# A change to a kernel

A Trainium2 kernel in raw Bass. Each change is traced through the code before it is run; then its result is given, and at the end why.

## The inputs

From the reference program:

~~~python
kernel_name = 'mk_perceiver_d1_seqx_r8_b6b185'
~~~

The reference program's inputs, by name, type and shape:

~~~text
x: float32 [16, 32, 512]
ctx_4096: float32 [16, 512, 512]
L0_xattn_W_lin1: float32 [64, 256]
L0_xattn_b_lin1: float32 [64]
L0_xattn_W_lin2: float32 [64, 256]
L0_xattn_b_lin2: float32 [64]
L0_xattn_W_conv1: float32 [32, 64]
L0_xattn_W_conv2: float32 [64, 64]
L0_xattn_W_conv3: float32 [32, 128]
L0_attn_norm_w: float32 [512]
L0_attn_in_proj_w: float32 [18560, 512]
L0_attn_conv_w: float32 [10240, 4]
L0_attn_conv_b: float32 [10240]
L0_attn_dt_bias: float32 [128]
L0_attn_A_log: float32 [128]
L0_attn_Dp: float32 [128]
L0_attn_gnorm_w: float32 [8192]
L0_attn_out_proj_w: float32 [512, 8192]
L0_ffn_w1q: float32 [1376, 128]
L0_ffn_a1: float32 [2, 512]
L0_ffn_b1: float32 [1376, 2]
L0_ffn_w3q: float32 [1376, 128]
L0_ffn_a3: float32 [2, 512]
L0_ffn_b3: float32 [1376, 2]
L0_ffn_w2q: float32 [512, 344]
L0_ffn_a2: float32 [2, 1376]
L0_ffn_b2: float32 [512, 2]
~~~

## The kernel

This version passes the check below. Parts that the changes do not touch are left out, as marked.

~~~python
from contextlib import ExitStack
import concourse.bass as bass
from concourse import mybir
F32 = mybir.dt.float32
F16 = mybir.dt.float16
BF16 = mybir.dt.bfloat16
I32 = mybir.dt.int32
ALU = mybir.AluOpType
ACT = mybir.ActivationFunctionType
X = mybir.AxisListType.X
B, S, D = 16, 32, 512
N = D
C = S
NT = N // 128
M = 4
K = 10
# ... lines 17 to 19 left out
PTS = 3
# ... lines 21 to 25 left out
GC = 32 * SUBS
RES = 3
# ... lines 28 to 31 left out
HEADS, HD, GR, NST, TAPS = 128, 64, 8, 128, 4
INNER = HEADS * HD
TOK = B * S
TT = TOK // 128
DT = D // 128
CT_ = INNER // 128
# ... lines 38 to 46 left out
        def _(sp):
            for s in semaphores[0::5]:
                sp.sem_clear(s)
        @block.tensor
        def _(pe):
            for s in semaphores[1::5]:
                pe.sem_clear(s)
        @block.vector
        def _(dve):
            for s in semaphores[2::5]:
                dve.sem_clear(s)
        @block.gpsimd
        def _(pool):
            for s in semaphores[3::5]:
                pool.sem_clear(s)
        @block.scalar
        def _(act):
            for s in semaphores[4::5]:
                act.sem_clear(s)
def chain(eng, sem):
    count = [0]
    def link(ins, wait=True):
        count[0] += 1
        ins.then_inc(sem, 1)
        if wait:
            eng.wait_ge(sem, count[0])
        return ins
    link.count = count
    return link
def keys_and_ranks(nc, io, scratch, rank, weights, latn, fixed):
    with ExitStack() as ctx:
        def sb(name, shape, dt=F32):
            return ctx.enter_context(nc.sbuf_tensor(name, shape, dt))
        used = []
        def sem(name):
            used.append(ctx.enter_context(nc.semaphore(name)))
            return used[-1]
        PAIRS = [(t, t2) for t in range(NT) for t2 in range(t + 1, NT)]
# ... lines 85 to 91 stand in the diff
        bst = sb("bst", [128, 4, 6])
        mv = sb("mv", [128, 4, 2])
        sd = sb("sd", [128, 4])
        rstd = sb("rstd", [128, 4])
        rtmp = sb("rtmp", [128, 4])
        co = sb("co", [48, N])
        cv = sb("cv", [48, N])
        ci = sb("ci", [48, N], I32)
# ... lines 100 to 103 left out
        A = sb("A", [128, 4, 3, P64], I32)
# ... lines 105 to 113 left out
        ident = sb("ident_w", [128, 128])
# ... lines 115 to 117 left out
        eff = sb("eff", [128, 2, 2, C, M])
        both = sb("both", [128, 2, C])
        coarse = sb("high_w", [128, 2, C], F16)
        inv = sb("inv", [128, 2])
        sign = sb("sign", [128, NT, 2, N], F16)
        less = sb("less", [128, NT, N], F16)
        tally = sb("tally", [128, 3, B, NT])
        below = sb("below", [128, M * B, NT])
        ones = sb("ones_r", [128, 1], F16)
        units = sb("units", [128, 2])
# ... lines 128 to 133 stand in the diff
        fixed_in = sem("fixed_in")
        q_in = sem("q_in")
        q_ready = sem("q_ready")
        var_ready = sem("var_ready")
        sd_ready = sem("sd_ready")
        latn_ready = sem("latn_ready")
# ... lines 140 to 142 left out
        keys_in = [sem("morton_in"), sem("hilbert_in")]
        w_in = sem("w_in")
        folded = sem("folded")
        scaled = sem("scaled")
        turned = sem("w_turned")
# ... lines 148 to 150 left out
        morton_diff = sem("morton_diff")
        hilbert_diff = sem("hilbert_diff")
        signed = sem("signed")
# ... lines 154 to 167 stand in the diff
        def _(sp):
            def store_keys(curve):
                sp.dma_start(scratch["pk"][2 * curve:2 * curve + 2].rearrange("m r (p i) -> p (m r) i", p=128),
                             p16[:, 2 * curve:2 * curve + 2, :, :].rearrange("p m r i -> p (m r) i"))\
                    .then_inc(keys_stored[curve], 16)
            sp.dma_start(co[:, :], io["coords"]).then_inc(co_in, 16)
            sp.dma_start(units[:, :], io["units"]).then_inc(units_in, 16)
            sp.dma_start(lat[:, :, :], io["x"].rearrange("(t p) d -> p t d", p=128)).then_inc(lat_in, 16)
# ... lines 176 to 179 left out
                sp.dma_start(qin[:, k, :], ci[k * B:(k + 1) * B, :].rearrange("b (j i) -> b j i", i=P64)).then_inc(q_in, 16)
            sp.wait_ge(idx_in, 64)
            sp.wait_ge(keys_ready, 3)
# ... lines 183 to 198 stand in the diff
        @block.tensor
        def _(pe):
            pe.sem_inc(summed, NS)
            pe.wait_ge(w_in, 16 * 7)
            for l in range(2):
                raw = pw[:, l * (C + 129):(l + 1) * (C + 129)]
                for m in range(M):
                    nc.tensor.matmul(raw[:, 0:C], convT[:, l, :],
# ... lines 207 to 210 left out
            last.then_inc(folded, 1)
# ... lines 212 to 217 left out
            def consumed(s):
                pe.wait_ge(signed, seen(s, True))
                if shared(s // NS):
                    pe.wait_ge(counted, seen(s, False))
            def differences(s):
                (curve, b), i = divmod(s // NS, B), s % NS
                for t in TURNS[i]:
                    bank, c0 = at_column(t)
# ... lines 226 to 233 stand in the diff
                g = s // NS
                (curve, b), t = divmod(g, B), s % NS
# ... lines 236 to 250 stand in the diff
                    differences(s)
# ... lines 252 to 266 stand in the diff
                act.dma_start(lin[:, l, :], io["lin" + str(l + 1)]).then_inc(w_in, 16)
                act.dma_start(convT[:, l, :], io["convT" + str(l + 1)]).then_inc(w_in, 16)
                act.dma_start(blin[:, l:l + 1], io["blin" + str(l + 1)]).then_inc(w_in, 16)
            act.dma_start(ident[:, :], io["ident"]).then_inc(w_in, 16)
            act.wait_ge(units_in, 16)
            for i, tile in enumerate((mv_key, st_key)):
# ... lines 273 to 284 stand in the diff
                            act.wait_ge(morton_diff, b * (2 * NS) + (2 * i + m + 1))
# ... lines 286 to 308 stand in the diff
            v = nc.vector
            done = [0, 0]
            def each(op, wait=True):
                for e in range(2):
                    if wait:
                        dve.wait_ge(v_chain, done[e])
                    link(op(e), False)
                    done[e] = link.count[0]
            def pieces(c):
# ... lines 318 to 335 left out
                for row, unit in enumerate((32.0, 1.0 / 32.0, 1.0)):
                    v.tensor_scalar(p16[:, m, row, :], pf[:, c, row, :, :], unit, None, ALU.mult).then_inc(keys_ready, 1)
            v.memset(ones[:, :], 1.0).then_inc(ones_ready, 1)
# ... lines 339 to 352 left out
            for a, b in ((sh, dl), (sl, dh), (sl, dl)):
                link(v.tensor_tensor(t1, a, b, ALU.mult))
                link(v.tensor_tensor(e, e, t1, ALU.subtract))
            link(v.tensor_tensor(t1, e, r, ALU.mult))
            link(v.tensor_tensor(s, s, t1, ALU.add))
            link(v.tensor_scalar(cv[:, :], co[:, :], cmin, s, ALU.subtract, ALU.mult))
            link(v.tensor_copy(ci[:, :], cv[:, :]))
            link(v.tensor_tensor(cg[:, :], ci[:, :], cv[:, :], ALU.is_gt))
            link(v.tensor_tensor(cf[:, :], ci[:, :], cg[:, :], ALU.subtract))
            v.tensor_scalar(ci[:, :], cf[:, :], 0.0, float(2 ** BITS - 1), ALU.max, ALU.min).then_inc(q_ready, 1)
# ... lines 363 to 379 stand in the diff
                low = 2 ** bit - 1
                each(lambda e: v.tensor_scalar(pos[:, e, :, :], A[:, 2 + e, :, :], 31 - bit, 31,
                                               ALU.logical_shift_left, ALU.arith_shift_right))
                each(lambda e: v.scalar_tensor_tensor(ax(e, 0), pos[:, e, 0, :], low, ax(e, 0),
                                                      ALU.bitwise_and, ALU.bitwise_xor))
                for i in (1, 2):
                    each(lambda e: v.tensor_tensor(u[:, 0, e, :], ax(e, 0), ax(e, i), ALU.bitwise_xor), i == 1)
                    each(lambda e: v.scalar_tensor_tensor(u[:, 1, e, :], u[:, 0, e, :], low, pos[:, e, i, :],
# ... lines 388 to 394 left out
            for bit in range(BITS - 1, 0, -1):
# ... lines 396 to 398 left out
                if bit == BITS - 1:
                    each(lambda e: v.tensor_scalar(u[:, 0, e, :], u[:, w, e, :], 2 ** bit - 1, None, ALU.bitwise_and))
                else:
                    each(lambda e: v.scalar_tensor_tensor(u[:, 0, e, :], u[:, w, e, :], 2 ** bit - 1, u[:, 0, e, :],
                                                          ALU.bitwise_and, ALU.bitwise_xor))
            for k in range(3):
                each(lambda e: v.tensor_tensor(ax(e, k), ax(e, k), u[:, 0, e, :], ALU.bitwise_xor), k == 0)
# ... lines 406 to 469 stand in the diff
    link(v.tensor_tensor(tmp, tmp, var, ALU.mult))
    link(v.tensor_scalar(tmp, tmp, -0.5, 1.5, ALU.mult, ALU.add))
    return link(v.tensor_tensor(out, out, tmp, ALU.mult))
def split16(v, link, high, low, whole):
    link(v.tensor_copy(high, whole))
    return link(v.tensor_tensor(low, whole, high, ALU.subtract))
def steps(eng, step, T, U):
# ... lines 477 to 483 left out
def gather_windows(nc, io, scratch, layer, O, feats, runs, perm, rank, fixed):
    with ExitStack() as ctx:
        def sb(name, shape, dt=F32):
            return ctx.enter_context(nc.sbuf_tensor(name + layer, shape, dt))
        used = []
        def sem(name):
            used.append(ctx.enter_context(nc.semaphore(name + "_gw" + layer)))
            return used[-1]
        H2 = EXT // 2
        ident, rep, place = (fixed[name] for name in ("ident", "rep", "place"))
# ... lines 494 to 499 left out
        unit = sb("unit_g", [128, 1])
# ... lines 501 to 503 left out
        QT = sb("QT", [128, 4, GROUPS, GC], F16)
# ... lines 505 to 525 left out
        SL = 128 // O
# ... lines 527 to 529 left out
        block = ctx.enter_context(nc.Block())
        def rows(tile, k, at, *dims):
            one = tile[:, k, at:at + 1]
# ... lines 533 to 535 left out
        def late(b):
            return isinstance(b, int) and b >= B - 2
        def store_centre(eng, k, r, m):
            c16 = scratch["c16"].rearrange("(m c) (s a x) -> m s c a x", m=2, s=SL, x=PADN)
            a = bass.ds(r * (4 // SL) + k // SL, 1)
            eng.dma_start(c16[m, k % SL][:, a, :].rearrange("c a x -> c (a x)"),
                          cen16[m * C:(m + 1) * C, k, :]).then_inc(q_out[k], 16)
        def store_windows(eng, k, r, m):
            q16 = scratch["q16"].rearrange("(c m) (e a g s x) -> m e s c a g x", m=M, e=SL // 2, g=GROUPS, s=2, x=GC)
            a = bass.ds(r * (4 // SL) + k // SL, 1)
            eng.dma_start(q16[m, k % SL // 2, k % 2][:, a, :, :].rearrange("c a g x -> c (a g) x"),
                          QT[m * C:(m + 1) * C, k, :, :]).then_inc(q_out[k], 16)
# ... lines 548 to 570 left out
        def _(pool):
            for tile in (cen, cen16):
                nc.gpsimd.memset(tile[:, :, LEAD:LEAD + 1], 0.0).then_inc(zeroed, 1)
                nc.gpsimd.memset(tile[:, :, N + 1:PADN], 0.0).then_inc(zeroed, 1)
            turns = QT[:, :, :, :].rearrange("p k g x -> p k (g x)").rearrange("p k (w x) -> p k w x", x=32 * RES)
            nc.gpsimd.memset(turns[:, :, :, PTS * K * RES:], 0.0).then_inc(zeroed, 1)
            nc.gpsimd.memset(turns[:, :, NSUB // RES:, 0:PTS * K * RES], 0.0).then_inc(zeroed, 1)
            pool.wait_ge(zeroed, ZEROS)
            for k in range(4):
                pool.sem_inc(q_out[k], QO)
        @block.vector
        def _(dve):
            v = nc.vector
            v.memset(unit[:, :], 1.0).then_inc(rank_turned, 1)
            v.tensor_scalar(minus_rank[:, :, :], rank[:, :, :], -1.0, None, ALU.mult).then_inc(rank_turned, 1)
            dve.sem_inc(l16_ready, 2)
            dve.sem_inc(q_v, 4 * QV)
            def step(k, at):
                if at(0):
                    (b, _), h = at(0), k % 2
                    dve.wait_ge(gathered, b + 1)
                    if not first(b):
                        dve.wait_ge(t16_ready, b + 1)
                        v.tensor_tensor(l16[:, h, :], ptok[:, h, 0:NT * C], t16[:, h, :],
                                        ALU.subtract).then_inc(l16_ready, 1)
                    for mt in range(HOT):
                        if first(b) and mt == HOT // 2:
                            dve.wait_ge(t16_ready, b + 1)
                            v.tensor_tensor(l16[:, h, :], ptok[:, h, 0:NT * C], t16[:, h, :],
                                            ALU.subtract).then_inc(l16_ready, 1)
# ... lines 601 to 603 left out
                if at(1):
# ... lines 605 to 611 left out
                    for n in range(PTS):
                        v.tensor_tensor(flat[:, 0:W3, n * K:(n + 1) * K, :],
                                        rows(ext, k, LEAD * K + HALF - 1 + n, (PTS * RES, W3), (1, K), (PTS, RES)),
                                        rows(cen, k, n, (PTS * RES, W3), (0, K), (PTS, RES)),
                                        ALU.subtract).then_inc(q_v, 1)
                    dve.wait_ge(q_v, b * QV + 5 * QV - 1)
                    v.tensor_tensor(flat[:, 0, 0:PTS * K, 0:2].rearrange("p (n j) r -> p n j r", n=PTS),
                                    rows(ext, k, 0, (K, PTS), (1, K), (K * PTS, 2)),
                                    rows(cen, k, 0, (1, PTS), (0, K), (PTS, 2)), ALU.subtract).then_inc(q_v, 1)
# ... lines 621 to 654 left out
        def _(act):
# ... lines 656 to 659 left out
            def distance(b, j):
                mt = HOT + j
                nc.scalar.activation(apart[:, j % 3, :], place[:, :], ACT.Abs,
                                     bias=minus_rank[:, bass.ds(b + perm[mt // NT] * B, 1), mt % NT])\
                    .then_inc(apart_ready, 1)
            def hots(b, h, j0, j1):
                if j0 == 0:
                    distance(b, 0)
                for j in range(j0, j1):
# ... lines 669 to 672 left out
                    nc.scalar.activation(onehot[:, h, HOT + j, :], apart[:, j % 3, :], ACT.Relu, scale=-1.0,
                                         bias=unit[:, :]).then_inc(late_hot, 1)
# ... lines 675 to 708 left out
def window_attention(nc, io, scratch, layer, O, W, hmax, stat):
    T = B * GROUPS
    SL = 128 // O
    U = RV = 8
    NQ = 8
    ND = 4
# ... lines 715 to 719 left out
    with ExitStack() as ctx:
        def sb(name, shape, dt=F32):
            return ctx.enter_context(nc.sbuf_tensor(name + layer, shape, dt))
# ... lines 723 to 725 left out
        def sem(name):
            used.append(ctx.enter_context(nc.semaphore(name + "_wa" + layer)))
            return used[-1]
# ... lines 729 to 739 left out
        A = sb("Ap", [128, ND, GC])
# ... lines 741 to 762 left out
        turned = sem("turned_p")
# ... lines 764 to 769 left out
        block = ctx.enter_context(nc.Block())
# ... lines 771 to 788 left out
        def _(sp):
            q16 = scratch["q16"].rearrange("p (e q s x) -> p e q s x", e=SL // 2, s=2, x=GC)
            c16 = scratch["c16"].rearrange("p (s q x) -> p s q x", s=SL, x=GP)
            def step(k, at):
                if at(0) and k % 2 == 0:
# ... lines 794 to 796 left out
                    src = q16[:, k % SL // 2, bass.ds(pack(r, k), 1), :, :].rearrange("p q s x -> p (q s) x")
# ... lines 798 to 803 left out
                if at(4) and k % 2 == 0:
# ... lines 805 to 809 left out
                    src = c16[:, k0 % SL:k0 % SL + 2, bass.ds(pack(r, k0), 1), :].rearrange("p s q x -> p s (q x)")
# ... lines 811 to 836 left out
                        nc.tensor.matmul(pQ[:, p, u // PB, o + 32:o + BW], qx[u], W["neigh_lo"][:, 0:O],
                                         start=False, stop=True, skip_group_check=True)
# ... lines 839 to 856 left out
                        nc.tensor.matmul(out, W["center"][:, 32 * half:32 * half + 32], ctr, start=True, stop=False)
# ... lines 858 to 937 left out
        def _(act):
# ... lines 939 to 948 left out
            def step(k, at):
# ... lines 950 to 960 left out
                if at(6) and (k - 6) % SL == SL - 1:
                    (t, r), k6 = at(6), (k - 6) % U
                    q, p = pack(r, k6), k6 // SL % 2
                    rows = pH[:, p, 0:GC].rearrange("p (s x) -> p s x", x=32)[:, :, 0:PTS * K]
                    act.wait_ge(mixed, q + 1 + RV // SL)
                    act.wait_ge(hmax_done, q + 1)
                    nc.scalar.activation(Hs[:, p, :].rearrange("p (s x) -> p s x", x=PTS * K), rows, ACT.Copy,
                                         accum_out=stat[:, 0, bass.ds(q, 1)]).then_inc(copied, 1)
# ... lines 969 to 973 left out
                if at(6) and (k - 6) % SL == SL - 1:
# ... lines 975 to 978 left out
                    nc.scalar.activation(junk[:, p, :], Hs[:, p, :], ACT.Square,
                                         accum_out=stat[:, 1, bass.ds(q, 1)]).then_inc(squared, 1)
            steps(act, step, T, U)
def instance_scales(v, link, dve, A, W, stat, part, mean, var, root, scale, shift, tmp, var_ready, root_ready):
    amax, bias = W["amax"][:, :], W["bias"][:, :]
# ... lines 984 to 996 left out
    A = B * O // 128
    with ExitStack() as ctx:
        def sb(name, shape, dt=F32):
            return ctx.enter_context(nc.sbuf_tensor(name + layer, shape, dt))
        used = []
        def sem(name):
            used.append(ctx.enter_context(nc.semaphore(name + "_in" + layer)))
            return used[-1]
        part = sb("part", [128, 2, A])
# ... lines 1006 to 1023 left out
        block = ctx.enter_context(nc.Block())
        @block.tensor
        def _(pe):
            pe.wait_ge(w_in, 16)
            for q in range(TT):
                nc.tensor.matmul(ph[:, q, :], w[:, 0, :], latn[:, q, :], start=True, stop=False)
            for q in range(TT):
                pe.wait_ge(y_ready, q + 1)
                for s0, n0, n1 in RUNS:
                    at = q * PADN + s0
                    last = nc.tensor.matmul(ph[:, q, n0:n1], w[:, 1, :], hmax[:, at:at + n1 - n0], start=False,
                                            stop=n1 == N)
                last.then_inc(joined, 1)
        @block.scalar
        def _(act):
            act.wait_ge(var_ready, 1)
            nc.scalar.activation(root[:, :], var[:, :], ACT.Sqrt).then_inc(root_ready, 1)
            act.wait_ge(scale_ready, 1)
            for a in range(A):
                y = hmax[:, a * PADN:(a + 1) * PADN]
                nc.scalar.activation(y, y, ACT.Identity, scale=scale[:, a:a + 1], bias=shift[:, a:a + 1])\
                    .then_inc(y_scaled, 1)
            for q in range(TT):
                act.wait_ge(joined, q + 1)
                nc.scalar.activation(latn[:, q, :], ph[:, q, :], ACT.Copy).then_inc(kept, 1)
        @block.vector
        def _(dve):
            v = nc.vector
            link = chain(dve, v_chain)
            instance_scales(v, link, dve, A, W, stat, part, mean, var, root, scale, shift, tmp, var_ready, root_ready)
            dve.sem_inc(scale_ready, 1)
            for a in range(A):
                y = hmax[:, a * PADN:(a + 1) * PADN]
                dve.wait_ge(y_scaled, a + 1)
                v.scalar_tensor_tensor(y, y, SLOPE, y, ALU.mult, ALU.max).then_inc(y_ready, 1)
        @block.sync
        def _(sp):
            sp.dma_start(w[:, :, :], io["conv3"]).then_inc(w_in, 16)
            for a in range(A):
                sp.wait_ge(y_ready, a + 1)
                sp.dma_start(scratch["f1"][:, a, :], hmax[:, a * PADN:(a + 1) * PADN]).then_inc(stored, 16)
            sp.wait_ge(stored, 16 * A)
def join_features(nc, io, w, kept, f2, W, stat, x1, row):
    A = B * 2 * C // 128
    HQ = TT // 2
    with ExitStack() as ctx:
        def sb(name, shape, dt=F32):
            return ctx.enter_context(nc.sbuf_tensor(name, shape, dt))
        used = []
        def sem(name):
            used.append(ctx.enter_context(nc.semaphore(name)))
            return used[-1]
        lat = sb("lat_j", [128, TT, D])
        part = sb("part_j", [128, 2, A])
# ... lines 1078 to 1084 left out
        mv = sb("mv_j", [128, TT, 2])
# ... lines 1086 to 1088 left out
        rstd = sb("rstd_j", [128, TT])
# ... lines 1090 to 1105 left out
        rstd_ready = sem("rstd_ready_j")
# ... lines 1107 to 1111 left out
        block = ctx.enter_context(nc.Block())
        @block.sync
        def _(sp):
            sp.dma_start(lat[:, :, :], io["x"].rearrange("(t p) d -> p t d", p=128)).then_inc(lat_in, 16)
        @block.tensor
        def _(pe):
            for q in range(TT):
                nc.tensor.matmul(ph[:, q, :], w[:, 4, :], kept[:, q, :], start=True, stop=False)
            for q in range(TT):
                for e in range(2):
                    pe.wait_ge(y_ready, 2 * q + e + 1)
                    for s0, n0, n1 in RUNS:
                        at = (2 * q + e) * PADN + s0
                        last = nc.tensor.matmul(ph[:, q, n0:n1], w[:, 2 + e, :], f2[:, at:at + n1 - n0], start=False,
                                                stop=e == 1 and n1 == N)
                last.then_inc(joined, 1)
# ... lines 1128 to 1192 left out
        def sb(name, shape, dt=F32):
            return ctx.enter_context(nc.sbuf_tensor(name, shape, dt))
        rank = sb("rank", [128, M * B, NT])
        fixed = {"ident": sb("ident_g", [32, 32]), "rep": sb("rep", [32, 128]), "place": sb("place", [128, EXT], F16)}
        latn = sb("latn", [128, TT, D])
# ... lines 1198 to 1200 left out
        weights = []
        for layer, O in (("1", C), ("2", 2 * C)):
            W = {n: sb(n + layer, [128, O], F16) for n in ("neigh_hi", "neigh_lo", "center")}
            W.update(amax=sb("amax" + layer, [128, 1]), bias=sb("bias" + layer, [128, 1]), O=O)
# ... lines 1205 to 1207 left out
        for l, (layer, O, feats, runs, perm) in enumerate((
                ("1", C, f0, ((0, 0, N),), (2, 0, 3, 1)),
                ("2", 2 * C, scratch["f1"], RUNS, (1, 3, 0, 2)))):
# ... lines 1211 to 1219 left out
    root, rstd, rtmp = (tmp[:, i, :] for i in range(3))
# ... lines 1221 to 1225 left out
def mamba_prepare(nc, io, scratch, P):
    NB = 2 * GR
    LATE = TAPS - 1
    with ExitStack() as ctx:
        def sb(name, shape, dt=F32):
            return ctx.enter_context(nc.sbuf_tensor(name, shape, dt))
        used = []
        def sem(name):
            used.append(ctx.enter_context(nc.semaphore(name)))
            return used[-1]
        ident = sb("ident_p", [128, 128])
# ... lines 1237 to 1246 left out
        sp_ = sb("sp", [128, 6, TOK])
# ... lines 1248 to 1250 left out
        W = sb("W_s", [128, 4, DT, 128])
# ... lines 1252 to 1256 left out
        pr = ctx.enter_context(nc.psum_tensor("pr_p", [128, 4, 512], F32))
# ... lines 1258 to 1262 left out
        turned = sem("turned_h")
# ... lines 1264 to 1288 left out
        block = ctx.enter_context(nc.Block())
# ... lines 1290 to 1292 left out
        def _(sp):
            def weights(t):
                sp.dma_start(W[:, t % 4, :, :], io["in_proj"][2 * CT_ + channel(t)]).then_inc(t_in[t % 4], 16)
            sp.dma_start(ident[:, :], io["ident"]).then_inc(i_in, 16)
            for dst, src in ((nw[:, :], io["norm_w"]), (P["conv"][:, :], io["conv"]),
                             (wdt[:, :, :], io["in_proj"][2 * CT_ + 2 * GR]), (hp[:, :], io["head_par"])):
                sp.dma_start(dst, src).then_inc(w_in, 16)
            for t in range(4):
                weights(t)
            sp.dma_start(causal[:, :], io["causal"]).then_inc(l_in, 16)
            sp.dma_start(later[:, :, :], io["later"].bitcast(BF16)).then_inc(l_in, 16)
            for t in range(4, NB):
                sp.wait_ge(w_split, t - 3)
                weights(t)
# ... lines 1307 to 1498 left out
def mamba_mix(nc, io, scratch, P):
    T, U = CT_, TPG
    LATE = TAPS - 1
    with ExitStack() as ctx:
        def sb(name, shape, dt=F32):
            return ctx.enter_context(nc.sbuf_tensor(name, shape, dt))
# ... lines 1505 to 1507 left out
        def sem(name):
            used.append(ctx.enter_context(nc.semaphore(name)))
            return used[-1]
        ident = sb("ident_m", [128, 128])
        ones = sb("ones_m", [128, 1])
# ... lines 1513 to 1569 left out
        folded = sem("folded_m")
        ctx.callback(clear, nc, used)
        block = ctx.enter_context(nc.Block())
# ... lines 1573 to 1662 left out
        def _(act):
# ... lines 1664 to 1667 left out
            def step(k, at):
# ... lines 1669 to 1690 left out
                if at(0):
# ... lines 1692 to 1694 left out
                    nc.scalar.activation(cv[:, k % 2, :, :].rearrange("p b s -> p (b s)"), pX[:, :], ACT.Identity,
                                         scale=taps[:, bass.ds(t * 5 + TAPS - 1, 1)],
                                         bias=P["conv"][:, bass.ds(t * 5 + TAPS, 1)]).then_inc(tapped, 1)
# ... lines 1698 to 1712 left out
        def _(dve):
# ... lines 1714 to 1726 left out
            def step(k, at):
# ... lines 1728 to 1778 left out
                if at(0):
                    t, r = at(0)
                    dve.wait_ge(tapped, t + 1)
                    raw = pX[:, :].rearrange("p (b s) -> p b s", b=B)
                    for d in range(1, TAPS):
                        if d > 1:
                            dve.wait_ge(conved, t * LATE + LATE + d - 1)
                        late = cv[:, k % 2, :, d:]
# ... lines 1787 to 1829 left out
def feed_forward(nc, io, scratch, P, out):
    with ExitStack() as ctx:
        def sb(name, shape, dt=F32):
            return ctx.enter_context(nc.sbuf_tensor(name, shape, dt))
        used = []
        def sem(name):
            used.append(ctx.enter_context(nc.semaphore(name)))
            return used[-1]
        HT = 4 * FR
        LR = 38
        UP = 2.0 ** 10
        ident = sb("ident_f", [128, 128])
# ... lines 1842 to 1849 left out
        rows = sb("rows_f", [LR, 4])
# ... lines 1851 to 1856 left out
        mv = sb("mv_f", [128, TT, 2])
# ... lines 1858 to 1882 left out
        turned = sem("turned_f")
# ... lines 1884 to 1911 left out
        block = ctx.enter_context(nc.Block())
# ... lines 1913 to 1917 left out
        def _(sp):
            sp.dma_start(ident[:, :], io["ident"]).then_inc(i_in, 16)
            sp.dma_start(w13[:, 0, :], io["w1"]).then_inc(w_in, 16)
            sp.dma_start(w13[:, 1, :], io["w3"]).then_inc(w_in, 16)
            sp.dma_start(a13[:, :, :], io["a13"]).then_inc(a_in, 16)
            sp.dma_start(rows[:, :], io["rows"]).then_inc(b_in, 16)
            sp.dma_start(b13[:, :], io["b13"]).then_inc(b_in, 16)
            sp.dma_start(a2[:, :, :], io["a2"]).then_inc(w2_in, 16)
            sp.dma_start(w2[:, :, :], io["w2"]).then_inc(w2_in, 16)
            sp.dma_start(b2[:, :], io["b2"]).then_inc(w2_in, 16)
            for q in range(TT):
                sp.wait_ge(res_ready, q + 1)
                sp.dma_start(out.rearrange("b s d -> (b s) d")[q * 128:(q + 1) * 128, :], res[:, q, :])\
                    .then_inc(stored, 16)
            sp.wait_ge(stored, 16 * TT)
        @block.scalar
        def _(act):
# ... lines 1935 to 1959 left out
            nc.scalar.activation(uf16[:, 0, FR - 1, :], uf[:, FR - 1, :], ACT.Copy).then_inc(uf_high, 1)
        @block.vector
        def _(dve):
# ... lines 1963 to 1969 left out
            for d in range(DT):
                dve.wait_ge(turned, d + 1)
# ... lines 1972 to 1978 left out
            def low(i):
                dve.wait_ge(w_high, i + 1)
                v.scalar_tensor_tensor(W16[:, i, 1, :], w13[:, i, :], UP, W16[:, i, 0, :],
                                       ALU.mult, ALU.subtract).then_inc(w_split, 1)
            low(0)
            dve.wait_ge(x_high, 1)
            v.tensor_tensor(X16[:, 1, :], xf[:, :], X16[:, 0, :], ALU.subtract).then_inc(x_split, 1)
# ... lines 1986 to 1994 left out
            v.scalar_tensor_tensor(B16[:, :], b13[:, :], rows[:, 2:3], bh[:, :], ALU.mult, ALU.add).then_inc(b_split, 1)
# ... lines 1996 to 1998 left out
            for n in range(HT):
# ... lines 2000 to 2009 left out
                v.tensor_tensor(u16[:, n % 2, 1, :], u_of(n), u16[:, n % 2, 0, :], ALU.subtract).then_inc(u_split, 1)
# ... lines 2011 to 2013 left out
                if n % 4 == 3 and n >= 4:
                    r = n // 4 - 1
                    dve.wait_ge(uf_high, r + 1)
                    v.tensor_tensor(uf16[:, 1, r, :], uf[:, r, :], uf16[:, 0, r, :], ALU.subtract).then_inc(uf_split, 1)
# ... lines 2018 to 2027 left out
        def _(pool):
            for n in range(HT):
                if n % 4:
                    pool.wait_ge(u_ready, n + 1)
                    if n % 4 == 1:
                        pool.wait_ge(u_high, n)
                        pool.wait_ge(u_split, n)
                    else:
                        pool.wait_ge(uf_ready, 3 * (n // 4) + n % 4 - 1)
                    nc.gpsimd.tensor_tensor(uf[:, n // 4, :], uf[:, n // 4, :], u[:, n % 2, :], ALU.add)\
                        .then_inc(uf_ready, 1)
        @block.tensor
        def _(pe):
            pe.wait_ge(i_in, 16)
            pe.wait_ge(xn_ready, 1)
            for d in range(DT):
# ... lines 2044 to 2046 left out
                last.then_inc(turned, 1)
# ... lines 2048 to 2097 left out
def program(nc, io, scratch, out):
    with ExitStack() as ctx:
        def sb(name, shape):
            return ctx.enter_context(nc.sbuf_tensor(name, shape, F32))
        P = {"acc": sb("acc", [128, TT, D]), "row": sb("row", [128, 3, TT])}
        cross_attention(nc, io, scratch, P["acc"], P["row"])
        with ExitStack() as mctx:
# ... lines 2105 to 2112 left out
            mamba_prepare(nc, io, scratch, P)
            mamba_mix(nc, io, scratch, P)
        feed_forward(nc, io, scratch, P, out)
def constants():
# ... lines 2117 to 2124 stand in the diff
    lead = np.where(e < LEAD * K, np.minimum(e % K, e // K + LEAD), -1)
    place = np.where(e < (LEAD + 1) * K, lead, np.minimum(e - (LEAD + 1) * K, N - 1))
    c["place"] = np.tile(place.astype(np.float16), (128, 1))
    x = np.arange(32)
    batch, tok = np.arange(128) // S, np.arange(128)
    same = batch[:, None] == batch[None, :]
    upto = (tok % S)[:, None] <= np.arange(S)[None, :]
# ... lines 2132 to 2140 left out
def kernel(**inputs):
# ... lines 2142 to 2193 left out
    scratch = {"f0": dram("f0", (B * C, N)),
# ... lines 2195 to 2201 left out
~~~

## The check

Each version is built for the chip and then run in the instruction-level simulator with its race detector on. The run must end, and the outputs must be finite and agree with the reference within bounds. A version can fail by a data race, a semaphore race, a deadlock, NaN or inf, wrong values, a read of memory that it has not written, or a refusal by the build. The simulator fills memory that was never written with NaN and refuses most reads of bytes that still belong to an earlier tile. The race detector takes semaphore waits and drains, with what follows from them, as order. Queue order serves between TensorE's matmuls and transposes, except in the row-tile case below; on another engine it does not order a compute instruction's write after an earlier compute instruction's read, whatever the distance. It also counts as data races, when nothing orders them, two engines on one PSUM bank and 32-partition quadrant, reads included; two matmuls from different row tiles of one tiling mode into one bank and quadrant; and two Pool instructions in which different Q7 cores both read or both write the same 16 partitions, the cores being counted from each operand's start partition. A wait on an engine's compute instruction covers its earlier compute instructions. Most reads of SBUF or PSUM bytes last written under another tensor's name are refused, padding included.

## Change 1, to the kernel above

~~~diff
--- before.py
+++ after.py
@@ -85,7 +85,7 @@
         TURNS = [(0,), (1,), (2, 3)]
         NS = len(TURNS)
         STEPS = 2 * B * NS
-        SOLO = 9
+        SOLO = 10
         mv_key = sb("mv_key", [128, B, N + 2], F16)
         st_key = sb("st_key", [128, B, N + 2], F16)
         lat = sb("lat", [128, 4, D])
@@ -128,6 +128,8 @@
         pw = ctx.enter_context(nc.psum_tensor("pw", [128, 512], F32))
         diff = ctx.enter_context(nc.psum_tensor("diff", [128, NS, 2, 512], F32))
         sums = ctx.enter_context(nc.psum_tensor("sums", [128, 512], F32))
+        part, late = (bank[:, 0:2 * B * len(PAIRS)].rearrange("p (x k) -> p x k", k=len(PAIRS)) for bank in (sums, pw))
+        turns = tally[:, :, :, :].rearrange("p m b t -> p (m b) t")
         lat_in = sem("lat_in")
         co_in = sem("co_in")
         idx_in = sem("idx_in")
@@ -154,14 +156,22 @@
         counted = sem("counted")
         summed = sem("summed_r")
         v_chain = sem("v_chain_keys")
+        p_chain = sem("p_chain_keys")
+        rstd_ready = sem("rstd_ready")
+        inv_ready = sem("inv_ready")
+        raw_ready = sem("raw_ready")
+        sides_ready = sem("sides_ready")
+        sides = sb("sides", [128, 6 * C])
+        morton_sums = sem("morton_sums")
+        raws = sb("raws", [128, 2 * (C + 129)])
+        early = sb("early", [128, 2 * B, len(PAIRS)])
+        morton_ranked = sem("morton_ranked")
         ctx.callback(clear, nc, used)
         block = ctx.enter_context(nc.Block())
-        def load_keys(eng, m):
-            for h in range(2):
-                for tile, at in ((mv_key, 32 * m + 4 * h), (st_key, 32 * m + 4 * h + 2)):
-                    eng.dma_start(tile[at:at + 2, :, 0:N],
-                                  scratch["pk"][m, 2 * h:2 * h + 2, :].rearrange("r (b n) -> r b n", b=B))\
-                        .then_inc(keys_in[m // 2], 16)
+        def load_keys(eng, curve, tile, at):
+            eng.dma_start(tile[64 * curve + at:64 * curve + 64:8, :, 0:N],
+                          scratch["pk"][2 * curve:2 * curve + 2].rearrange("m r (b n) -> (m r) b n", b=B))\
+                .then_inc(keys_in[curve], 16)
         def at_column(t):
             return diff[:, min(t, NS - 1), :, :], 0 if t == NT - 1 else t * 128
         @block.sync
@@ -183,16 +193,16 @@
             store_keys(0)
             sp.wait_ge(keys_stored[0], 16)
             sp.wait_ge(filled, 2)
-            load_keys(sp, 0)
+            load_keys(sp, 0, mv_key, 0)
             sp.wait_ge(keys_ready, 6)
             store_keys(1)
             sp.wait_ge(keys_stored[1], 16)
-            for m in (2, 3):
-                load_keys(sp, m)
+            load_keys(sp, 1, mv_key, 0)
+            load_keys(sp, 1, st_key, 4)
             for name in ("rep", "place"):
                 sp.dma_start(fixed[name][:, :], io[name]).then_inc(fixed_in, 16)
             sp.dma_start(fixed["ident"][:, :], io["ident"][0:32, 0:32]).then_inc(fixed_in, 16)
-            sp.wait_ge(latn_ready, 1)
+            sp.wait_ge(latn_ready, 4)
             sp.dma_start(scratch["f0"].rearrange("(t p) d -> p t d", p=128), latn[:, :, :]).then_inc(stored, 16)
             sp.wait_ge(stored, 16)
             sp.wait_ge(fixed_in, 48)
@@ -226,8 +236,8 @@
                     for e in range(2):
                         m = 2 * curve + e
                         last = nc.tensor.matmul(bank[:, e, c0:c0 + N - t * 128],
-                                                st_key[32 * m:32 * m + 8, b, t * 128:t * 128 + 128],
-                                                mv_key[32 * m:32 * m + 8, b, t * 128:N], start=True, stop=True)
+                                                st_key[32 * m:32 * m + 32, b, t * 128:t * 128 + 128],
+                                                mv_key[32 * m:32 * m + 32, b, t * 128:N], start=True, stop=True)
                         if t == TURNS[i][-1]:
                             last.then_inc((morton_diff, hilbert_diff)[curve], 1)
             def column_sums(s):
@@ -236,15 +246,23 @@
                 for e in range(2):
                     rows = less[:, t, :] if shared(g) and e else sign[:, t, e, :]
                     for t2 in range(t + 1, NT):
-                        at = ((2 * curve + e) * B + b) * len(PAIRS) + PAIRS.index((t, t2))
-                        last = nc.tensor.matmul(sums[:, at:at + 1], rows[:, t2 * 128:t2 * 128 + 128], ones[:, :],
+                        at = (e * B + b) * len(PAIRS) + PAIRS.index((t, t2))
+                        last = nc.tensor.matmul((sums, pw)[curve][:, at:at + 1], rows[:, t2 * 128:t2 * 128 + 128], ones[:, :],
                                                 start=True, stop=True)
                 last.then_inc(summed, 1)
-            pe.wait_ge(keys_in[0], 16 * 8)
+            pe.wait_ge(scaled, 2)
+            for l, W in enumerate(weights):
+                O = W["O"]
+                for side in range(2):
+                    last = nc.tensor.transpose(pw[:, 2 * C * l + side * O:2 * C * l + (side + 1) * O],
+                                               eff[0:O, l, side, :, :].rearrange("p c m -> p (c m)"), ident[0:O, 0:O])
+            last.then_inc(turned, 1)
+            pe.wait_ge(keys_in[0], 16 * 2)
+            pe.wait_ge(sides_ready, 1)
             pe.wait_ge(ones_ready, 1)
             for s in range(STEPS + 2):
                 if s == STEPS // 2:
-                    pe.wait_ge(keys_in[1], 16 * 8)
+                    pe.wait_ge(keys_in[1], 16 * 2)
                 if s < STEPS:
                     if s >= NS:
                         consumed(s - NS)
@@ -252,15 +270,6 @@
                 if s >= 2:
                     consumed(s - 2)
                     column_sums(s - 2)
-                if s == STEPS // 2 + 2:
-                    pe.wait_ge(scaled, 2)
-                    for l, W in enumerate(weights):
-                        O = W["O"]
-                        for side in range(2):
-                            last = nc.tensor.transpose(pw[:, 2 * C * l + side * O:2 * C * l + (side + 1) * O],
-                                                       eff[0:O, l, side, :, :].rearrange("p c m -> p (c m)"),
-                                                       ident[0:O, 0:O])
-                    last.then_inc(turned, 1)
         @block.scalar
         def _(act):
             for l in range(2):
@@ -273,12 +282,17 @@
                 whole = tile[:, :, :].rearrange("p b n -> p (b n)").bitcast(F32)
                 nc.scalar.activation(whole, units[:, i:i + 1].to_broadcast([128, B * (N + 2) // 2]), ACT.Copy)\
                     .then_inc(filled, 1)
+                if tile is mv_key:
+                    act.wait_ge(folded, 1)
+                    nc.scalar.activation(raws[:, :], pw[:, 0:2 * (C + 129)], ACT.Copy).then_inc(raw_ready, 1)
             act.wait_ge(var_ready, 1)
             nc.scalar.activation(sd[:, :], mv[:, :, 1], ACT.Sqrt).then_inc(sd_ready, 1)
+            act.wait_ge(turned, 1)
+            nc.scalar.activation(sides[:, :], pw[:, 0:6 * C], ACT.Copy).then_inc(sides_ready, 1)
             act.wait_ge(keys_stored[0], 16)
             act.wait_ge(filled, 2)
-            load_keys(act, 1)
-            with act.Fori(0, SOLO) as b:
+            load_keys(act, 0, st_key, 4)
+            for b in range(SOLO):
                 for i, tiles in enumerate(TURNS):
                     for t in tiles:
                         for m in range(2):
@@ -286,23 +300,23 @@
                             act.wait_ge(summed, b * NS + (i + 1))
                             bank, c0 = at_column(t)
                             nc.scalar.activation(sign[:, t, m, t * 128:N], bank[:, m, c0:c0 + N - t * 128], ACT.Sign,
-                                                 accum_out=tally[:, m, bass.ds(b, 1), t]).then_inc(signed, 1)
-            with act.Fori(SOLO, B) as b:
+                                                 accum_out=tally[:, m, b, t:t + 1]).then_inc(signed, 1)
+            for b in range(SOLO, B):
                 for i, tiles in enumerate(TURNS):
                     for t in tiles:
                         act.wait_ge(morton_diff, b * (2 * NS) + (2 * i + 1))
                         act.wait_ge(summed, b * NS + (i + 1))
                         bank, c0 = at_column(t)
                         nc.scalar.activation(sign[:, t, 0, t * 128:N], bank[:, 0, c0:c0 + N - t * 128], ACT.Sign,
-                                             accum_out=tally[:, 0, bass.ds(b, 1), t]).then_inc(signed, 1)
-            with act.Fori(0, B) as b:
+                                             accum_out=tally[:, 0, b, t:t + 1]).then_inc(signed, 1)
+            for b in range(B):
                 for i, tiles in enumerate(TURNS):
                     for t in tiles:
                         act.wait_ge(hilbert_diff, b * (2 * NS) + (2 * i + 1))
                         act.wait_ge(summed, b * NS + (B * NS + i + 1))
                         bank, c0 = at_column(t)
                         nc.scalar.activation(sign[:, t, 0, t * 128:N], bank[:, 0, c0:c0 + N - t * 128], ACT.Sign,
-                                             accum_out=tally[:, 2, bass.ds(b, 1), t]).then_inc(signed, 1)
+                                             accum_out=tally[:, 2, b, t:t + 1]).then_inc(signed, 1)
         @block.vector
         def _(dve):
             link = chain(dve, v_chain)
@@ -363,17 +377,24 @@
             dve.wait_ge(lat_in, 16)
             for t in range(3):
                 link(v.bn_stats(bst[:, t, :], lat[:, t, :]), False)
+            dve.wait_ge(raw_ready, 1)
+            for l, W in enumerate(weights):
+                raw = raws[:, l * (C + 129):(l + 1) * (C + 129)]
+                link(v.tensor_reduce(W["amax"][:, :], raw[:, 0:C + 128], X, ALU.max, apply_absolute_value=True), l == 1)
+            for W in weights:
+                link(v.tensor_scalar(W["amax"][:, :], W["amax"][:, :], 1e-30, None, ALU.max), W is weights[-1])
+            for l, W in enumerate(weights):
+                v.reciprocal(inv[:, l:l + 1], W["amax"][:, :]).then_inc(inv_ready, 1)
             dve.wait_ge(q_in, 48)
-            turns = A[:, :, :, :].rearrange("p (a e) k i -> p e a k i", e=2)
+            codes = A[:, :, :, :].rearrange("p (a e) k i -> p e a k i", e=2)
             for k in range(3):
                 src = qin[:, k, :].unsqueeze(1).to_broadcast([128, 2, P64])
-                each(lambda e: v.tensor_copy(turns[:, e, :, (k if e == 0 or k == 2 else 1 - k), :], src), False)
+                each(lambda e: v.tensor_copy(codes[:, e, :, (k if e == 0 or k == 2 else 1 - k), :], src), False)
             pieces(0)
             link(v.bn_stats(bst[:, 3, :], lat[:, 3, :]))
             for t in range(4):
                 link(v.bn_aggr(mv[:, t, :], bst[:, t, :]), t == 3)
             v.tensor_scalar(mv[:, :, 1], mv[:, :, 1], EPS, None, ALU.add).then_inc(var_ready, 1)
-            link(v.memset(eff[:, :, 0, :, :].rearrange("p l c m -> p l (c m)"), 0.0), False)
             def ax(e, k):
                 return A[:, 2 + e, k, :]
             for bit in range(BITS - 1, 0, -1):
@@ -406,64 +427,83 @@
             pieces(1)
             dve.wait_ge(sd_ready, 1)
             inverse_root(v, link, rstd[:, :], mv[:, :, 1], sd[:, :], rtmp[:, :])
-            for t in range(4):
-                last = v.tensor_scalar(latn[:, t, :], lat[:, t, :], mv[:, t, 0:1], rstd[:, t:t + 1],
-                                       ALU.subtract, ALU.mult)
-                if t < 3:
-                    link(last)
-            last.then_inc(latn_ready, 1)
-            dve.wait_ge(folded, 1)
-            for l, W in enumerate(weights):
-                raw = pw[:, l * (C + 129):(l + 1) * (C + 129)]
-                link(v.tensor_copy(W["bias"][:, :], raw[:, C + 128:C + 129]))
-                link(v.tensor_reduce(W["amax"][:, :], raw[:, 0:C + 128], X, ALU.max, apply_absolute_value=True))
-                link(v.tensor_scalar(W["amax"][:, :], W["amax"][:, :], 1e-30, None, ALU.max))
-                link(v.reciprocal(inv[:, l:l + 1], W["amax"][:, :]))
-                link(v.tensor_scalar(both[:, l, :], raw[:, 0:C], inv[:, l:l + 1], None, ALU.mult))
-                link(v.tensor_copy(coarse[:, l, :], both[:, l, :]))
-                copies = eff[:, l, 0, :, :].rearrange("p c m -> p (c m)")
-                link(v.tensor_copy(copies[:, 0:C], coarse[:, l, :]))
-                link(v.tensor_tensor(copies[:, C:2 * C], both[:, l, :], coarse[:, l, :], ALU.subtract))
-                v.tensor_scalar(eff[:, l, 1, :, :].rearrange("p c m -> p (c m)"), raw[:, C:C + 128],
-                                inv[:, l:l + 1], None, ALU.mult).then_inc(scaled, 1)
-            with dve.Fori(SOLO, B) as b:
+            dve.sem_inc(rstd_ready, 1)
+            for b in range(SOLO, B):
                 for i, tiles in enumerate(TURNS):
                     for t in tiles:
                         dve.wait_ge(morton_diff, b * (2 * NS) + (2 * i + 2))
                         dve.wait_ge(summed, b * NS + (i + 1))
                         bank, c0 = at_column(t)
                         v.tensor_scalar(less[:, t, t * 128:N], bank[:, 1, c0:c0 + N - t * 128], 0.0, 0.0, ALU.is_lt,
-                                        ALU.add, accum_out=rank[:, bass.ds(b + B, 1), t]).then_inc(counted, 1)
-            with dve.Fori(0, B) as b:
+                                        ALU.add, accum_out=rank[:, B + b, t:t + 1]).then_inc(counted, 1)
+            for b in range(B):
                 for i, tiles in enumerate(TURNS):
                     for t in tiles:
                         dve.wait_ge(hilbert_diff, b * (2 * NS) + (2 * i + 2))
                         dve.wait_ge(summed, b * NS + (B * NS + i + 1))
                         bank, c0 = at_column(t)
                         v.tensor_scalar(less[:, t, t * 128:N], bank[:, 1, c0:c0 + N - t * 128], 0.0, 0.0, ALU.is_lt,
-                                        ALU.add, accum_out=rank[:, bass.ds(b + 3 * B, 1), t]).then_inc(counted, 1)
-            dve.wait_ge(turned, 1)
-            for l, W in enumerate(weights):
-                O = W["O"]
-                link(v.tensor_copy(W["center"][:, 0:O], pw[:, 2 * C * l:2 * C * l + O]))
-                split16(v, link, W["neigh_hi"][:, 0:O], W["neigh_lo"][:, 0:O], pw[:, 2 * C * l + O:2 * C * l + 2 * O])
+                                        ALU.add, accum_out=rank[:, 3 * B + b, t:t + 1]).then_inc(counted, 1)
+                if b == 1:
+                    v.tensor_copy(early[:, :, :], part[:, :, :]).then_inc(morton_sums, 1)
             dve.wait_ge(summed, (2 * B + 1) * NS)
             dve.wait_ge(signed, (2 * SOLO + B - SOLO + B) * NT)
             dve.wait_ge(counted, (B - SOLO + B) * NT)
-            part = sums[:, 0:M * B * len(PAIRS)].rearrange("p (x k) -> p x k", k=len(PAIRS))
-            link(v.memset(below[:, :, 0], 0.0))
-            link(v.tensor_copy(below[:, :, 1:3], part[:, :, 0:2]))
-            link(v.tensor_tensor(below[:, :, 2], below[:, :, 2], part[:, :, 3], ALU.add))
-            link(v.tensor_reduce(below[:, :, 3], part[:, :, 2:6:2], X, ALU.add))
-            link(v.tensor_tensor(below[:, :, 3], below[:, :, 3], part[:, :, 5], ALU.add))
-            turns = tally[:, :, :, :].rearrange("p m b t -> p (m b) t")
-            for r0, r1 in ((0, B + SOLO), (2 * B, 3 * B)):
-                link(v.tensor_tensor(turns[:, r0:r1, :], turns[:, r0:r1, :], below[:, r0:r1, :], ALU.subtract))
-                link(v.tensor_scalar(rank[:, r0:r1, :], turns[:, r0:r1, :], -0.5, (N - 1) / 2.0, ALU.mult, ALU.add))
-            for r0, r1 in ((B + SOLO, 2 * B), (3 * B, 4 * B)):
-                for t in range(1, NT):
-                    last = rank[:, r0:r1, t]
-                    link(v.scalar_tensor_tensor(last, last, 128.0 * t, below[:, r0:r1, t], ALU.add, ALU.subtract))
+            h = slice(2 * B, 4 * B)
+            link(v.memset(below[:, h, 0], 0.0), False)
+            link(v.tensor_copy(below[:, h, 1:3], late[:, :, 0:2]), False)
+            link(v.tensor_reduce(below[:, h, 3], late[:, :, 2:6:2], X, ALU.add))
+            link(v.tensor_tensor(below[:, h, 2], below[:, h, 2], late[:, :, 3], ALU.add), False)
+            link(v.tensor_tensor(below[:, h, 3], below[:, h, 3], late[:, :, 5], ALU.add))
+            one, two = slice(2 * B, 3 * B), slice(3 * B, 4 * B)
+            link(v.tensor_tensor(turns[:, one, :], turns[:, one, :], below[:, one, :], ALU.subtract), False)
+            for t in range(1, NT):
+                link(v.scalar_tensor_tensor(rank[:, two, t], rank[:, two, t], 128.0 * t, below[:, two, t], ALU.add,
+                                            ALU.subtract), t == NT - 1)
+            link(v.tensor_scalar(rank[:, one, :], turns[:, one, :], -0.5, (N - 1) / 2.0, ALU.mult, ALU.add))
+            dve.wait_ge(morton_ranked, 1)
+        @block.gpsimd
+        def _(pool):
+            link = chain(pool, p_chain)
+            g = nc.gpsimd
+            link(g.memset(eff[:, :, 0, :, :].rearrange("p l c m -> p l (c m)"), 0.0))
+            pool.wait_ge(raw_ready, 1)
+            pool.wait_ge(inv_ready, 2)
+            for l, W in enumerate(weights):
+                raw = raws[:, l * (C + 129):(l + 1) * (C + 129)]
+                link(g.tensor_copy(W["bias"][:, :], raw[:, C + 128:C + 129]))
+                link(g.tensor_scalar(both[:, l, :], raw[:, 0:C], inv[:, l:l + 1], None, ALU.mult))
+                link(g.tensor_copy(coarse[:, l, :], both[:, l, :]))
+                copies = eff[:, l, 0, :, :].rearrange("p c m -> p (c m)")
+                link(g.tensor_copy(copies[:, 0:C], coarse[:, l, :]))
+                link(g.tensor_tensor(copies[:, C:2 * C], both[:, l, :], coarse[:, l, :], ALU.subtract))
+                g.tensor_scalar(eff[:, l, 1, :, :].rearrange("p c m -> p (c m)"), raw[:, C:C + 128],
+                                inv[:, l:l + 1], None, ALU.mult).then_inc(scaled, 1)
+            pool.wait_ge(sides_ready, 1)
+            for l, W in enumerate(weights):
+                O = W["O"]
+                link(g.tensor_copy(W["center"][:, 0:O], sides[:, 2 * C * l:2 * C * l + O]))
+                split16(g, link, W["neigh_hi"][:, 0:O], W["neigh_lo"][:, 0:O], sides[:, 2 * C * l + O:2 * C * l + 2 * O])
+            pool.wait_ge(rstd_ready, 1)
+            for t in range(4):
+                g.tensor_scalar(latn[:, t, :], lat[:, t, :], mv[:, t, 0:1], rstd[:, t:t + 1],
+                                ALU.subtract, ALU.mult).then_inc(latn_ready, 1)
+            pool.wait_ge(morton_sums, 1)
+            pool.wait_ge(signed, (SOLO + B) * NT)
+            pool.wait_ge(counted, (B - SOLO) * NT)
+            h = slice(0, 2 * B)
+            link(g.memset(below[:, h, 0], 0.0))
+            link(g.tensor_copy(below[:, h, 1:4], early[:, :, 0:3]))
+            link(g.tensor_tensor(below[:, h, 2], below[:, h, 2], early[:, :, 3], ALU.add))
+            for k in (4, 5):
+                link(g.tensor_tensor(below[:, h, 3], below[:, h, 3], early[:, :, k], ALU.add))
+            solo, two = slice(0, B + SOLO), slice(B + SOLO, 2 * B)
+            link(g.tensor_tensor(turns[:, solo, :], turns[:, solo, :], below[:, solo, :], ALU.subtract))
+            link(g.tensor_scalar(rank[:, solo, :], turns[:, solo, :], -0.5, (N - 1) / 2.0, ALU.mult, ALU.add))
+            for t in range(1, NT):
+                link(g.tensor_scalar(rank[:, two, t], rank[:, two, t], 128.0 * t, None, ALU.add))
+                link(g.tensor_tensor(rank[:, two, t], rank[:, two, t], below[:, two, t], ALU.subtract))
+            pool.sem_inc(morton_ranked, 1)
 def inverse_root(v, link, out, var, root, tmp):
     link(v.reciprocal(out, root))
     link(v.tensor_tensor(tmp, out, out, ALU.mult))
@@ -2117,8 +2157,10 @@
     import numpy as np
     c = {}
     c["idx"] = ((np.arange(B * N) % N).reshape(128, -1) / 512.0).astype(np.float16)
-    unit = np.array([[-2.0 ** 15, 2.0 ** 15], [-2.0 ** -10, 2.0 ** -10]], np.float16)
-    c["units"] = np.repeat(unit, 2, 1).view(np.float32)[np.arange(128) // 4 % 2]
+    unit = np.zeros((32, 2), np.float16)
+    unit[4::8, 0] = [-2.0 ** 15, -2.0 ** 15, -2.0 ** -10, -2.0 ** -10]
+    unit[0::8, 1] = [2.0 ** 15, 2.0 ** 15, 2.0 ** -10, 2.0 ** -10]
+    c["units"] = np.tile(np.repeat(unit, 2, 1).view(np.float32), (4, 1))
     c["ident"] = np.eye(128, dtype=np.float32)
     c["rep"] = np.tile(np.eye(C, dtype=np.float32), (1, M))
     e = np.arange(EXT)
~~~

### Trace

1. The diff, in order:
- `SOLO` 9 to 10.
- `part`, `late`: 192-column views of the PSUM tensors `sums` and `pw`; `turns`: a view of `tally`.
- New semaphores `p_chain`, `rstd_ready`, `inv_ready`, `raw_ready`, `sides_ready`, `morton_sums`, `morton_ranked`; new SBUF `sides`, `raws`, `early`.
- `load_keys`: one DMA per tile and curve, every eighth partition; `keys_in` goal 32.
- SP: the new loads, and `latn_ready` at 4.
- PE: key matmuls over 32 rows; Hilbert sums go to `pw`; transposes move ahead of the steps.
- ACT: copies `pw` to `raws` and to `sides`; `Fori` becomes `range`.
- DVE: amax and reciprocal move early; weight work, `latn` and Morton ranks leave for Pool; `early` is copied at b == 1.
- Pool: a new program.
- `units`: a new 32-row pattern.

2. Key layout. `tile[64 * curve + at:64 * curve + 64:8, ...]` with at=0 gives partitions 0, 8, ..., 56, and at=4 gives 4, 12, ..., 60: eight each, matching `(m r)` = 2×4. For m=0, `mv_key` rows 0, 8, 16, 24 hold r0..r3 and `st_key` rows 4, 12, 20, 28 hold r0..r3. The partners are `unit[0::8, 1]` = 2^15, 2^15, 2^-10, 2^-10 in `st_key`, and `unit[4::8, 0]`, their negatives, in `mv_key`. The remaining rows are zero in both. m=1 starts at partition 32 and the tile repeats every 32, so it agrees. The old row factors were the same numbers. `units` stays 128×2 fp32: `np.repeat` gives (32, 4) fp16, viewed as (32, 2), tiled four times.

3. Are all 32 contraction rows written before PE reads them? ACT fills both tiles on 128 partitions. SP and ACT wait `filled` 2 before loading, and PE waits `keys_in[0]` at 32 (one DMA from SP, one from ACT), then `keys_in[1]` at 32 (both from SP). Two DMAs share a semaphore, but the wait is for the whole total, which the Trainium skill's DMA page accepts as landing. Hilbert loads touch partitions 64 to 127 while Morton matmuls read 0 to 63. Closed.

4. Does the new row order harm the sums? Taken row by row, r0 cancels against -r0, then r1, then r2, then r3. That is at least as kind to fp32 as the earlier order. A summation that grouped rows eight apart would add all key pieces of one side before cancelling and could lose low bits; the Trainium skill does not state the order inside a 32-row contraction. A small risk remains here.

5. `pw` reuse. PE folds and increments `folded`. ACT waits `folded`, copies 2*(32+129) = 322 columns into `raws`, and increments `raw_ready`. The former DVE code read those same columns on all partitions, so they are written. PE next writes `pw` after `pe.wait_ge(scaled, 2)`, increments that Pool makes only after `raw_ready`. The transposes fill columns 0..63 for l=0 and 64..191 for l=1, which is `6 * C` = 192. ACT waits `turned` and copies 192. PE waits `sides_ready` before any column sum. The fp32 copies leave nothing unwritten. Closed, with no shared bank access unordered.

6. Deadlock around the new early transposes? PE waits `scaled`, Pool waits `inv_ready`, DVE needs `raw_ready`, ACT needs `units_in` and `folded`, PE needs `w_in`. ACT issues the `w_in` DMAs first, and SP issues `units` before its waits. DVE's `inv_ready` precedes its `q_in` wait, and `q_ready`, which feeds those coordinates, is earlier on DVE. ACT's `var_ready` wait is met by DVE without `sides_ready`, and `sd_ready` comes before ACT's wait on `turned`. Pool's wait on `sides_ready` comes after `scaled`. No cycle in the printed lines.

7. Pool operands. `raws`, `sides`, `early`, `lat`, `mv`, `rstd`, `tally`, `rank`, `below` and `eff` are SBUF; no Pool operand is PSUM, which that engine cannot access. Every access starts at partition 0 and covers 128, so each core keeps its own 16. The dependent operations use `link` with its wait. The `scaled` pair is unlinked: each writes a separate `eff[:, l, 1]` that only PE reads, after count 2. `eff` side 0 is cleared before the copies into columns 0..63 of 128. Closed.

8. `latn`. Pool waits `rstd_ready`, which DVE's sequencer raises after the last `link` of `inverse_root` has waited. `mv` is older on that chain: ACT's `sd_ready` followed `var_ready`. `lat` came through DVE's `lat_in` wait. The four outputs are distinct, and SP waits for 4. Closed.

9. DVE amax. Both reductions are chained with a wait at l == 1, both clamps with a wait at the last, then the two reciprocals. Reads of `amax` are ordered. The removed `eff` memset was an unwaited link, and later `each` waits take `link.count`, so the count stays true. `turns` became `codes` inside DVE; whether the omitted body of `pieces` names `turns` is not visible.

10. Column sums. at = (e*16 + b)*6 + pair runs 0..191 in each bank. Morton goes to `sums`, Hilbert to `pw`. At b == 1, the DVE wait before the last turn is summed ≥ 1*3 + 48 + 3 = 54. PE's initial increment is 3, so 51 steps are complete, past Morton's 48. `early` is therefore copied when PE no longer writes `sums`; PE is in `pw`, another bank. At the end `summed` ≥ 99 = 3 + 96 covers all of `late`. Closed.

11. Final counts. Morton `signed`: 10*2*4 + 6*4 = 104, and Pool waits (10+16)*4 = 104. `counted`: Pool waits 24 = 6*4. The Hilbert increments come from the same engine and are later. DVE waits signed (20+6+16)*4 = 168 and counted 88, both exact. `shared` and `seen` have omitted bodies; their dependence on `SOLO` cannot be read.

12. Do Pool and DVE overlap while both rank? Pool touches `below` 0..31, `tally` rows 0..25, `rank` 0..31. DVE touches `below` 32..63, `tally` 32..47, `rank` 32..63; ACT writes `tally` 32..47. Disjoint. Row 26 onward of `tally`'s second plane is never written, and `solo` = 0..25 does not read it.

13. Rank arithmetic. The pairs are (0,1), (0,2), (0,3), (1,2), (1,3), (2,3). Pool forms t=1: 0; t=2: 1+3; t=3: 2+4+5. DVE forms t=3 from `late[:, :, 2:6:2]`, that is 2 and 4, plus 5. Its unwaited links precede a waited one on which the readers depend: the reduction covers the memset and copy, and the last `rank` of `two` covers the `turns` subtraction. In each `tensor_tensor` on `late` the first input, `below`, is SBUF, so only one tensor comes from PSUM. DVE's last wait on `morton_ranked` is met by `pool.sem_inc` after a waited link.

14. Row tiles. Morton e=0 and e=1 use rows 0 and 32 into different banks; Hilbert uses 64 and 96, after `consumed` for the earlier use. The transposes of 32 and 64 rows both start at row 0. New SBUF is 768 + 1288 + 768 bytes per partition, a small growth.

15. No fault was found. The riskiest new access is DVE's read of `sums` beside running PE work, closed by `dve.wait_ge(summed, b * NS + (B * NS + i + 1))` at b=1 with the Hilbert sums in `pw`. The remaining doubts are the summation order of step 4 and the omitted helper bodies. The forecast is a pass.

Verdict before the run: it passes the check (chance of passing: 80 in 100).

### Result

The version passed the check. It also gave the right result on a Trainium2 chip.

## Why change 1 passed

A near version failed with a data race:

~~~text
PsumBankConflict: PSUM bank conflict (core 0): Activation READ(pw) and the earlier DVE READ(pw) both use PSUM bank 0, partitions 0-31, and nothing orders them: the earlier instruction is DVE instruction #31 and engine Activation is only synchronized with DVE instructions through #0.
Prior Instruction I-1644 : DVE TensorReduce out=[dt.float32@amax2_set:[[1, 128], [1, 1]]] in=[dt.float32@pw_set+161:[[512, 128], [1, 160]]] op=AluOpType.max axis=AxisListType.X apply_absolute_value=True  update:S[v_chain_keys]++1
[cut]
~~~

From that version to this one (the hunks that bear on the fault; 5 others are left out):

~~~diff
--- before.py
+++ after.py
@@ -245,9 +247,17 @@
                     rows = less[:, t, :] if shared(g) and e else sign[:, t, e, :]
                     for t2 in range(t + 1, NT):
-                        at = ((2 * curve + e) * B + b) * len(PAIRS) + PAIRS.index((t, t2))
-                        last = nc.tensor.matmul(sums[:, at:at + 1], rows[:, t2 * 128:t2 * 128 + 128], ones[:, :],
+                        at = (e * B + b) * len(PAIRS) + PAIRS.index((t, t2))
+                        last = nc.tensor.matmul((sums, pw)[curve][:, at:at + 1], rows[:, t2 * 128:t2 * 128 + 128], ones[:, :],
                                                 start=True, stop=True)
                 last.then_inc(summed, 1)
+            pe.wait_ge(scaled, 2)
+            for l, W in enumerate(weights):
+                O = W["O"]
+                for side in range(2):
+                    last = nc.tensor.transpose(pw[:, 2 * C * l + side * O:2 * C * l + (side + 1) * O],
+                                               eff[0:O, l, side, :, :].rearrange("p c m -> p (c m)"), ident[0:O, 0:O])
+            last.then_inc(turned, 1)
             pe.wait_ge(keys_in[0], 16 * 2)
+            pe.wait_ge(sides_ready, 1)
             pe.wait_ge(ones_ready, 1)
             for s in range(STEPS + 2):
@@ -282,8 +283,11 @@
                 nc.scalar.activation(whole, units[:, i:i + 1].to_broadcast([128, B * (N + 2) // 2]), ACT.Copy)\
                     .then_inc(filled, 1)
-            act.wait_ge(folded, 1)
-            nc.scalar.activation(raws[:, :], pw[:, 0:2 * (C + 129)], ACT.Copy).then_inc(raw_ready, 1)
+                if tile is mv_key:
+                    act.wait_ge(folded, 1)
+                    nc.scalar.activation(raws[:, :], pw[:, 0:2 * (C + 129)], ACT.Copy).then_inc(raw_ready, 1)
             act.wait_ge(var_ready, 1)
             nc.scalar.activation(sd[:, :], mv[:, :, 1], ACT.Sqrt).then_inc(sd_ready, 1)
+            act.wait_ge(turned, 1)
+            nc.scalar.activation(sides[:, :], pw[:, 0:6 * C], ACT.Copy).then_inc(sides_ready, 1)
             act.wait_ge(keys_stored[0], 16)
             act.wait_ge(filled, 2)
@@ -374,7 +378,7 @@
             for t in range(3):
                 link(v.bn_stats(bst[:, t, :], lat[:, t, :]), False)
-            dve.wait_ge(folded, 1)
+            dve.wait_ge(raw_ready, 1)
             for l, W in enumerate(weights):
-                raw = pw[:, l * (C + 129):(l + 1) * (C + 129)]
+                raw = raws[:, l * (C + 129):(l + 1) * (C + 129)]
                 link(v.tensor_reduce(W["amax"][:, :], raw[:, 0:C + 128], X, ALU.max, apply_absolute_value=True), l == 1)
             for W in weights:
@@ -442,12 +446,5 @@
                                         ALU.add, accum_out=rank[:, 3 * B + b, t:t + 1]).then_inc(counted, 1)
                 if b == 1:
-                    v.tensor_copy(early[:, :, :], part[:, 0:2 * B, :]).then_inc(morton_sums, 1)
-                if b == 4:
-                    dve.wait_ge(turned, 1)
-                    for l, W in enumerate(weights):
-                        O = W["O"]
-                        link(v.tensor_copy(W["center"][:, 0:O], pw[:, 2 * C * l:2 * C * l + O]), False)
-                        split16(v, link, W["neigh_hi"][:, 0:O], W["neigh_lo"][:, 0:O],
-                                pw[:, 2 * C * l + O:2 * C * l + 2 * O])
+                    v.tensor_copy(early[:, :, :], part[:, :, :]).then_inc(morton_sums, 1)
             dve.wait_ge(summed, (2 * B + 1) * NS)
             dve.wait_ge(signed, (2 * SOLO + B - SOLO + B) * NT)
~~~

The likeliest place to break was PSUM tensor `pw`: fold results, the transposes and now the Hilbert column sums all use it. The rule, from the message and from the PSUM page of the Trainium skill, is that two engines on one bank and 32-partition quadrant need an order, reads included.

In the near version DVE and ACT both waited only on `folded` and then both read `pw`: DVE's `tensor_reduce` over `raw = pw[...]`, ACT's copy into `raws`. Nothing ordered the two reads, and the message names them as Activation READ(pw) against DVE READ(pw) in bank 0.

In this version ACT alone reads the fold. DVE runs `dve.wait_ge(raw_ready, 1)` and takes `raw = raws[...]`, which is SBUF. The later uses form a chain: PE's transposes wait `scaled`, which Pool raises after `raw_ready`; ACT's copy to `sides` waits `turned`; PE's column sums wait `sides_ready`; DVE reads `late` only after `dve.wait_ge(summed, (2 * B + 1) * NS)`. The former DVE read of `pw` at `b == 4` is gone, so it cannot meet the Hilbert sums now placed there.

The trace in hindsight. Step 5 decided it, with step 10 for the last reader; step 9 skipped quoting `dve.wait_ge(raw_ready, 1)`, the repaired wait.

Step 12 counts rows over all of `tally`, so "Row 26 onward of `tally`'s second plane" means rows 26 to 31. Rows 16 to 25 of that plane are written, and `solo` reads no row past 25.

The counts 192, 54, 99, 104, 168 and 88 recount correctly. The pass, and the right result on the chip, settle the summation order doubted in step 4 for the inputs run, and the left-out bodies of `pieces`, `seen` and `shared` on which steps 9 and 11 rested.

To carry over. When a change adds a second engine's read of a PSUM bank, check that a semaphore orders it against every other engine's access to that bank and quadrant, reads included; one engine copying to SBUF with the others waiting on that copy does so.
